# A change to a kernel

A Trainium2 kernel in raw Bass for eight cores. Each change is traced through the code before it is run; then its result is given, and at the end why.

## The inputs

From the reference program:

~~~python
kernel_name = 'mk_vit_tower_postln_d1_tok_img768_r4_0d0924'
~~~

The reference program's inputs, by name, type and shape, before any split over the cores:

~~~text
x: float32 [64, 3, 96, 96]
L0_tok_w: float32 [192, 3, 16, 16]
L0_tok_b: float32 [192]
L0_attn_ln_w: float32 [192]
L0_attn_ln_b: float32 [192]
L0_attn_mf_in_w: float32 [768, 192]
L0_attn_mf_conv_w: float32 [384, 4]
L0_attn_mf_conv_b: float32 [384]
L0_attn_mf_xproj_w: float32 [44, 384]
L0_attn_mf_dt_w: float32 [384, 12]
L0_attn_mf_dt_b: float32 [384]
L0_attn_mf_A_log: float32 [384, 16]
L0_attn_mf_D: float32 [384]
L0_attn_mf_out_w: float32 [192, 384]
L0_attn_mb_in_w: float32 [768, 192]
L0_attn_mb_conv_w: float32 [384, 4]
L0_attn_mb_conv_b: float32 [384]
L0_attn_mb_xproj_w: float32 [44, 384]
L0_attn_mb_dt_w: float32 [384, 12]
L0_attn_mb_dt_b: float32 [384]
L0_attn_mb_A_log: float32 [384, 16]
L0_attn_mb_D: float32 [384]
L0_attn_mb_out_w: float32 [192, 384]
L0_attn_proj_w: float32 [192, 384]
L0_attn_proj_b: float32 [192]
L0_ffn_phi: float32 [192, 64, 1]
L0_ffn_scale: float32 [1]
L0_ffn_w1: float32 [64, 192, 768]
L0_ffn_b1: float32 [64, 768]
L0_ffn_w2: float32 [64, 768, 192]
L0_ffn_b2: float32 [64, 192]
~~~

## The kernel

This version passes the check below. Parts that the changes do not touch are left out, as marked.

~~~python
import concourse.bass as bass
from concourse import mybir
from contextlib import ExitStack
F32, BF16 = mybir.dt.float32, mybir.dt.bfloat16
ALU = mybir.AluOpType
ACT = mybir.ActivationFunctionType
AX = mybir.AxisListType
CORES = 8
ALL_IMAGES, COLORS, SIDE, PATCH = 64, 3, 96, 16
GRID = SIDE // PATCH
M = GRID * GRID
IMAGES = ALL_IMAGES // CORES
T = IMAGES * M
# ... lines 14 to 21 left out
CH = DI // 128
W = CH * T
HALF = W // 2
C_ROWS = 3
NS, DR = 16, 12
BC = 2 * NS
SPLIT = 3 * BC
XD = SPLIT + DR
BLK = 2 * M
NBLK = T // BLK
EXPERTS, HID = 64, 768
# ... lines 33 to 46 left out
BANK = 512
PACK128 = {"conv_w": 2 * CH * 4, "conv_b": 2 * CH, "dt_b": 2 * CH, "d_skip": 2 * CH, "a_log": 2 * CH * NS}
# ... lines 49 to 59 left out
def allocate(nc, stack, buffers, shapes, dtype=F32):
    for name, shape in shapes.items():
        buffers[name] = stack.enter_context(nc.sbuf_tensor(name, shape, dtype))[:]
def semaphores(nc, stack, names):
    return [stack.enter_context(nc.semaphore(name)) for name in names.split()]
def bank(mem, k, cols=BANK, rows=128, off=0):
    return mem.psum[0:rows, k * BANK + off:k * BANK + off + cols]
def two_banks(mem, k, cols, rows=128):
    return mem.psum[0:rows, k * BANK:(k + 2) * BANK].rearrange("p (a t) -> p a t", a=2)[:, :, 0:cols]
# ... lines 69 to 74 left out
def row_stats(nc, mem, ve, rows_of, made=None, first=1):
# ... lines 76 to 85 left out
def normalise(nc, mem, ve, chain, rows_in, rows_out, std_ready, count, normed):
    ve.wait_ge(std_ready, count)
    chain.settle(ve, nc.vector.reciprocal(mem.rstd, mem.rstd))
    for i in range(NBLK):
        step = nc.vector.tensor_scalar(rows_out(i), rows_in(i), mem.moments[:, i, 0:1], mem.rstd[:, i:i + 1],
                                       ALU.subtract, ALU.mult)
# ... lines 92 to 105 left out
def patch_stage(nc, mem, w, loaded):
    with ExitStack() as stack:
        (w_loaded, row_loaded, ident_steps, prep, turned_w, kept_w, ws_made, ws_kept, high_made, rest_made, pool_rest_made, mid_made,
         low_made, acc_made, acc_used, own_used, chain_sem, spread, top, quantised, var_ready, std_ready, normed, cols_made,
         cols_kept, mixed, mix_kept, squared, phi_sums, phi_root, a_exp) = semaphores(
            nc, stack, " ".join("p_" + x for x in (
                "w_loaded row_loaded ident prep turned_w kept_w ws_made ws_kept high_made rest_made pool_rest_made mid_made "
                "low_made acc_made acc_used own_used chain spread top quantised var std normed cols_made "
                "cols_kept mixed mix_kept squared phi_sums phi_root a_exp").split()))
        x_loaded = semaphores(nc, stack, " ".join(f"p_x_loaded{p}" for p in range(PIECES)))
        tok_loaded = semaphores(nc, stack, "p_tok_loaded0 p_tok_loaded1")
        rows = [(mem.tok_ab, w["tok_ab"]), (mem.b_row, w["tok_b"].broadcast_to([BLK, D]))]
        loads = [(mem.packout, w["packout"]), (mem.pack96, w["pack96"]), (mem.pack128, w["pack128"]), (mem.xproj_wT, w["xproj_wT"]),
                 (mem.dt_wT[SPLIT:XD], w["dt_wT"]), (mem.proj_bias, w["proj_b"].broadcast_to([BLK, D])),
                 (mem.phi_scale, w["scale"].broadcast_to([DH, 1])), (mem.b1T, w["b1T"]), (mem.b2, w["b2"])]
# ... lines 121 to 137 left out
        with nc.Block() as block:
# ... lines 139 to 153 left out
            def _(pool):
# ... lines 155 to 158 left out
                step.settle(pool, nc.gpsimd.memset(mem.pick, 0.0))
                for k in range(3):
                    step.settle(pool, nc.gpsimd.affine_select(out=mem.pick, in_=mem.pick, compare_op=ALU.not_equal, fill=1.0,
# ... lines 162 to 167 left out
                nc.gpsimd.tensor_tensor(mem.phi_sq, mem.phi, mem.phi, ALU.mult).then_inc(squared, 1)
                pool.wait_ge(quantised, 1)
                step.settle(pool, nc.gpsimd.tensor_tensor(mem.h2, mem.h, mem.h, ALU.add))
                nc.gpsimd.tensor_tensor(mem.h2, mem.h2, mem.proj_bias.unsqueeze(1).broadcast_to([BLK, NBLK, D]), ALU.add)
            @block.scalar
            def _(act):
                def high(p):
# ... lines 175 to 177 left out
                    nc.scalar.activation(part(0, p), mem.x[p], ACT.Copy).then_inc(high_made, 1)
                def middle(p):
# ... lines 180 to 183 left out
                    nc.scalar.activation(part(1, p), mem.x[p], ACT.Copy).then_inc(mid_made, 1)
                def keep_mix(k):
                    act.wait_ge(mixed, k + 1)
                    nc.scalar.activation(mem.mix_wT[:, k // CH, k % CH, :], bank(mem, k % 2, D), ACT.Copy).then_inc(mix_kept, 1)
                high(0)
                for k, (at, chunks, chans) in enumerate(((6, slice(0, 4), slice(0, WIDE)), (7, slice(4, KC), slice(0, WIDE)),
                                                         (5, slice(0, KC), slice(WIDE, D)))):
                    act.wait_ge(turned_w, k + 1)
                    dst = mem.tok_wT[:, chunks, chans]
                    nc.scalar.activation(dst, bank(mem, at, dst.shape[1] * dst.shape[2]).rearrange("p (a m) -> p a m", a=dst.shape[1]),
                                         ACT.Copy).then_inc(kept_w, 1)
# ... lines 195 to 197 left out
                nc.scalar.activation(mem.ws_row, bank(mem, 4, D, BLK), ACT.Copy).then_inc(ws_kept, 1)
# ... lines 199 to 218 left out
            def _(ve):
# ... lines 220 to 226 left out
                def own_features():
                    ve.wait_ge(acc_made, 1)
                    ve.wait_ge(ws_kept, 1)
                    for k in range(2):
                        at = chain.add(nc.vector.tensor_tensor(mem.h[:, 2 * k:2 * k + 2, :], token_rows(k),
                                                               mem.ws_row.unsqueeze(1).broadcast_to([BLK, 2, D]), ALU.mult))
                    ve.wait_ge(row_loaded, 16 * len(rows))
                    ve.wait_ge(chain.sem, at)
                    nc.vector.tensor_tensor(mem.h, mem.h, mem.b_row.unsqueeze(1).broadcast_to([BLK, NBLK, D]), ALU.add).then_inc(own_used, 1)
# ... lines 236 to 246 left out
                for half in range(2):
# ... lines 248 to 250 left out
                    chain.settle(ve, nc.vector.tensor_scalar(scale, peak, 1.0 / QMAX, 1e-12, ALU.mult, ALU.add))
                    chain.settle(ve, nc.vector.reciprocal(inverse, scale))
                    chain.settle(ve, nc.vector.tensor_scalar(raw, raw, inverse, ROUND, ALU.mult, ALU.add))
# ... lines 254 to 270 left out
                for k in range(2):
                    at = chain.add(nc.vector.tensor_scalar(mem.ends[:, :, k], mem.ends[:, :, k], mem.wq_scale[:, k:k + 1],
                                                           mem.tok_ab[:, k:k + 1], ALU.mult, ALU.add))
# ... lines 274 to 280 left out
                chain.settle(ve, nc.vector.tensor_scalar(mem.q_scale, bank(mem, 6, 1, BLK, 256), 1.0 / QMAX, 1e-12, ALU.mult, ALU.add))
                chain.settle(ve, nc.vector.reciprocal(mem.q_inv, mem.q_scale))
                chain.settle(ve, nc.vector.tensor_scalar(mem.h, mem.h, mem.q_inv, ROUND, ALU.mult, ALU.add))
                chain.settle(ve, nc.vector.tensor_scalar(mem.h, mem.h, ROUND, QMAX, ALU.subtract, ALU.min))
                nc.vector.tensor_scalar(mem.h, mem.h, -QMAX - 1.0, mem.q_scale, ALU.max, ALU.mult).then_inc(quantised, 1)
                ve.wait_ge(quantised, 1)
                chain.settle(ve, row_stats(nc, mem, ve, lambda i: mem.h[:, i, :]))
                layernorm_scale(nc, mem, ve, chain, var_ready)
                normalise(nc, mem, ve, chain, lambda i: mem.h[:, i, :], lambda i: mem.hn[:, i, :], std_ready, 1, normed)
                ve.wait_ge(phi_root, 1)
                chain.settle(ve, nc.vector.tensor_scalar(mem.phi_n2, mem.phi_n2, 1e-12, None, ALU.max))
                chain.settle(ve, nc.vector.reciprocal(mem.phi_n2, mem.phi_n2))
                for half in range(2):
                    nc.vector.scalar_tensor_tensor(mem.phin[:, half], mem.phi.rearrange("p (a n) -> p a n", a=2)[:, half],
                                                   mem.phi_scale, mem.phi_n2, ALU.mult, ALU.mult)
                ve.wait_ge(a_exp, 1)
                nc.vector.tensor_scalar(mem.a_neg, mem.a_neg, -1.0, None, ALU.mult)
            @block.tensor
            def _(pe):
                def mix(k):
                    d, c = k // CH, k % CH
                    if k >= 2:
                        pe.wait_ge(mix_kept, k - 1)
                    for half in range(2):
                        q = 2 * d + half
                        last = nc.tensor.matmul(bank(mem, k % 2, D), mem.out_w[:, q * DI + c * 128:q * DI + (c + 1) * 128],
                                                mem.proj_wT[:, q * D:(q + 1) * D], start=half == 0, stop=half == 1)
                    last.then_inc(mixed, 1)
                pe.wait_ge(ident_steps, 2)
                pe.wait_ge(prep, 2)
                for kc in range(KC):
                    last = nc.tensor.transpose(bank(mem, 6 + kc // 4, 128, 128, kc % 4 * 128), mem.tok_raw[:, 0, kc * 128:(kc + 1) * 128], mem.ident)
                    if kc in (3, KC - 1):
                        last.then_inc(turned_w, 1)
                pe.wait_ge(prep, 3)
                for kc in range(KC):
                    last = nc.tensor.transpose(bank(mem, 5, NARROW, 128, kc * NARROW), mem.tok_raw[0:NARROW, 1, kc * 128:(kc + 1) * 128],
                                               mem.ident[0:NARROW, 0:NARROW])
                last.then_inc(turned_w, 1)
                nc.tensor.matmul(bank(mem, 4, WIDE, BLK), mem.wq_scale[:, 0:1].broadcast_to([128, BLK]), mem.ident,
                                 start=True, stop=True, skip_group_check=True)
                nc.tensor.matmul(bank(mem, 4, NARROW, BLK, WIDE), mem.wq_scale[0:NARROW, 1:2].broadcast_to([NARROW, BLK]),
                                 mem.ident[0:NARROW, 0:NARROW], start=False, stop=True, skip_group_check=True).then_inc(ws_made, 1)
                pe.wait_ge(kept_w, 3)
                for p in range(PIECES):
                    if p == 3:
                        pe.wait_ge(ws_kept, 1)
                    if p > 4:
                        pe.wait_ge(acc_used, p - 4)
                    for kind, ready in enumerate((high_made, mid_made, low_made)):
                        pe.wait_ge(ready, p + 1)
                        x = part(kind, p).rearrange("p (k t) -> p k t", k=KC)
                        for kc in range(KC):
                            first, final = kind == 0 and kc == 0, kind == 2 and kc == KC - 1
                            if p == 0:
                                for i in range(NBLK):
                                    last = nc.tensor.matmul(token_rows(i // 2)[:, i % 2], x[:, kc, i * BLK:(i + 1) * BLK], mem.tok_wT[:, kc, :],
                                                            start=first and i % 2 == 0, stop=final, skip_group_check=True)
                                continue
                            wide, narrow = features(p)
                            nc.tensor.matmul(wide, mem.tok_wT[:, kc, 0:WIDE], x[:, kc, :], start=first, stop=final, skip_group_check=True)
                            for h in range(2):
                                last = nc.tensor.matmul(narrow[h * NARROW:(h + 1) * NARROW], mem.tok_wT[:, kc, WIDE:D],
                                                        x[:, kc, h * HALF_PIECE:(h + 1) * HALF_PIECE], start=False, stop=final, skip_group_check=True)
                    last.then_inc(acc_made, 1)
                pe.wait_ge(w_loaded, 16 * len(loads))
                pe.wait_ge(own_used, 1)
                for k in range(CH):
                    mix(k)
                pe.wait_ge(top, 1)
                nc.tensor.transpose(bank(mem, 6, 128, 1), mem.one_max, mem.ident).then_inc(spread, 1)
                pe.wait_ge(top, 2)
                nc.tensor.matmul(bank(mem, 6, 1, BLK, 256), mem.ones[0:1, 0:BLK], mem.top_max, start=True, stop=True).then_inc(spread, 1)
                pe.wait_ge(squared, 1)
                for half in range(2):
                    last = nc.tensor.matmul(bank(mem, 7, EXPERTS, DH), mem.ones[0:DH, 0:DH],
                                            mem.phi_sq[:, half * EXPERTS:(half + 1) * EXPERTS], start=half == 0, stop=half == 1)
                last.then_inc(phi_sums, 1)
                for k in range(CH, 2 * CH):
                    mix(k)
                pe.wait_ge(quantised, 1)
                hold_clock(nc, mem, 7, 24)
                pe.wait_ge(normed, 2)
                for half in range(2):
                    for i in range(NBLK):
                        last = nc.tensor.transpose(bank(mem, 2 + half, BLK, DH, i * BLK), mem.hn[:, i, half * DH:(half + 1) * DH],
# ... lines 367 to 373 stand in the diff
           + [("dt", 1, c) for c in range(CH)])
READERS = {("u", 0): "v", ("u", 1): "v", ("z", 0): "a", ("z", 1): "a", ("xd", 0): "v", ("xd", 1): "v", ("dt", 0): "av", ("dt", 1): "v"}
def mixer_stage(nc, mem, w, loaded):
    with ExitStack() as stack:
        (made, act_freed, ve_freed, conv_started, conv_done, tap_chain, silu_done, xd_kept, high_kept, split_ready, exp_done, err_done, less_error,
         logged, sized, dt0_ready, dt1_ready, dtu0_ready, dtu1_ready, skip_ready, b_made, c_made, c_kept, decayed, in_made,
         scanned, z_made, last_z_made, y_added, y_whole, zeroed, gated, out_made, ve_chain, rest_made) = semaphores(
            nc, stack, " ".join("m_" + x for x in (
                "made act_freed ve_freed conv_started conv_done tap_chain silu xd_kept high_kept split_ready exp err less_error "
                "logged sized dt0_ready dt1_ready dtu0_ready dtu1_ready skip b_made c_made c_kept decayed in_made "
                "scanned z_made last_z y_added y_whole zeroed gated out_made ve_chain rest").split()))
        UNITS = 2 * NS
        def job(*what):
            return PRELUDE.index(what)
        def job_bank(*what):
            return (job(*what) + 6) % 8
        def freed(j, engine):
            return sum(engine in READERS[kind, d] for kind, d, _ in PRELUDE[:j + 1])
        def chunk(tile, c):
            return tile[:, c * T:(c + 1) * T]
        def chunks(tile):
            return tile.rearrange("p (c t) -> p c t", c=CH)
        def images(tile):
            return tile.rearrange("p (b t) -> p b t", t=M)
        def half(tile, a):
            return tile[:, a * HALF:(a + 1) * HALF]
        def t_exp(d):
            return mem.flow[2 * d]
        def t_one(d):
# ... lines 403 to 408 stand in the diff
                sp.wait_ge(made, len(PRELUDE))
                for pair in range(EARLY, EARLY + MIDDLE):
                    load_pair(sp, mem, w, pair, loaded)
                sp.wait_ge(gated, 2)
                load_w1(sp, mem, w, EARLY + MIDDLE, loaded)
            @block.tensor
            def _(pe):
                def project(j):
                    kind, d, c = PRELUDE[j]
                    if j >= 8:
                        pe.wait_ge(act_freed, freed(j - 8, "a"))
                        pe.wait_ge(ve_freed, freed(j - 8, "v"))
                    out = bank(mem, job_bank(kind, d, c), T)
                    if kind in "uz":
                        col = (c + (CH if kind == "z" else 0)) * 128
                        for part in range(2):
                            at = (2 * d + part) * 2 * DI + col
                            last = nc.tensor.matmul(out, mem.in_wT[:, at:at + 128], mem.hT[:, part, :], start=part == 0, stop=part == 1)
                    elif kind == "xd":
                        pe.wait_ge(silu_done, (d + 1) * CH)
                        for k in range(CH):
                            at = (d * CH + k) * XD
                            last = nc.tensor.matmul(out[0:XD], mem.xproj_wT[:, at:at + XD], chunk(mem.u[d], k), start=k == 0, stop=k == CH - 1)
                    else:
                        pe.wait_ge(xd_kept, d + 1)
                        last = nc.tensor.matmul(out, mem.dt_wT[SPLIT:XD, d * DI + c * 128:d * DI + (c + 1) * 128], mem.xd[d][SPLIT:XD],
                                                start=True, stop=True)
                    last.then_inc(made, 1)
# ... lines 437 to 451 stand in the diff
                    if u < UNITS - 1:
                        pe.wait_ge(z_made, u + 1)
                    for a in range(2):
                        if u == UNITS - 1:
                            pe.wait_ge(last_z_made, CH - 1 + a)
                        last = nc.tensor.matmul(bank(mem, Y_BANK[d] + a, HALF), mem.ident, half(mem.flow[u % 4], a), start=u == 0, stop=n == NS - 1)
                        if n == NS - 1:
                            last.then_inc(y_whole, 1)
                    if n < NS - 1:
                        last.then_inc(y_added, 1)
                def add_skip(d, a):
                    pe.wait_ge(skip_ready, d * CH + CH - 1 + a)
                    nc.tensor.matmul(bank(mem, Y_BANK[d] + a, HALF), mem.ident, half(mem.gated[d], a), start=d == 1, stop=False)
                def residual(i):
                    pe.wait_ge(gated, 1)
                    nc.tensor.matmul(out_psum(i), mem.ident[0:BLK, 0:BLK], mem.h2[:, i, :], start=i % 2 == 0, stop=False, skip_group_check=True)
                def out_product(d, c, i):
                    pe.wait_ge(gated, 2 * d + (1 if c == 0 else 2))
                    step = nc.tensor.matmul(out_psum(i), mem.gated[d][:, c * T + i * BLK:c * T + (i + 1) * BLK],
                                            mem.mix_wT[:, d, c, :], start=False,
                                            stop=d == 1 and c == CH - 1, skip_group_check=True)
                    return step
                def first_output(k):
                    if k < NBLK:
                        residual(k)
                    elif k < (1 + CH) * NBLK:
                        out_product(0, *divmod(k - NBLK, NBLK))
                for j in range(len(PRELUDE)):
                    project(j)
                pe.wait_ge(act_freed, freed(job("z", 1, CH - 1), "a"))
# ... lines 482 to 499 stand in the diff
                        add_skip(*divmod(SKIP_UNITS.index(u), 2))
                    if u == 5:
                        hold_clock(nc, mem, Y_BANK[1], 4)
                    if NS + 1 < u < UNITS - 1:
                        first_output(u - NS - 2)
                add_y(UNITS - 1)
                for k in range(NS - 3, (1 + CH) * NBLK):
                    first_output(k)
                for i in range(NBLK):
                    out_product(1, 0, i)
                for i in range(NBLK):
                    for c in range(1, CH):
                        step = out_product(1, c, i)
                    if i % 2 == 1:
                        step.then_inc(out_made, 1)
            @block.scalar
            def _(act):
                def start_conv(d, c):
                    act.wait_ge(made, job("u", d, c) + 1)
                    nc.scalar.activation(chunk(mem.u[d], c), bank(mem, job_bank("u", d, c), T), ACT.Identity,
                                         bias=mem.conv_b[:, d * CH + c:d * CH + c + 1],
                                         scale=mem.conv_w[:, (d * CH + c) * 4 + 3:(d * CH + c) * 4 + 4]).then_inc(conv_started, 1)
                def silu_channels(d):
                    for c in range(CH):
                        act.wait_ge(conv_done, d * CH + c + 1)
                        nc.scalar.activation(chunk(mem.u[d], c), chunk(mem.u[d], c), ACT.Silu).then_inc(silu_done, 1)
                def silu_gate(d, c):
                    act.wait_ge(made, job("z", d, c) + 1)
                    nc.scalar.activation(chunk(mem.gate[d], c), bank(mem, job_bank("z", d, c), T), ACT.Silu).then_inc(act_freed, 1)
                def keep_xd(d):
                    act.wait_ge(made, job("xd", d, 0) + 1)
                    xd_psum = bank(mem, job_bank("xd", d, 0), T, XD)
                    nc.scalar.activation(mem.xd[d][SPLIT:XD], xd_psum[SPLIT:XD], ACT.Copy).then_inc(xd_kept, 1)
                    nc.scalar.activation(mem.split[d], xd_psum[0:SPLIT], ACT.Copy).then_inc(high_kept, 1)
                def skip(d, c):
                    act.wait_ge((dtu0_ready, dtu1_ready)[d], 1)
                    nc.scalar.activation(chunk(mem.gated[d], c), chunk(mem.u[d], c), ACT.Copy,
                                         scale=mem.d_skip[:, d * CH + c:d * CH + c + 1]).then_inc(skip_ready, 1)
                def sizes():
                    for c in range(CH):
                        act.wait_ge(made, job("dt", 0, c) + 1)
                        nc.scalar.activation(chunk(t_exp(0), c), bank(mem, job_bank("dt", 0, c), T), ACT.Abs,
                                             bias=mem.dt_b[:, c:c + 1]).then_inc(act_freed, 1)
                def exp_sizes(d):
                    if d == 0:
                        act.wait_ge(act_freed, freed(job("dt", 0, CH - 1), "a"))
                    else:
                        act.wait_ge(sized, CH)
                    nc.scalar.activation(t_exp(d), t_exp(d), ACT.Exp, scale=(-1.0, 1.0)[d]).then_inc(exp_done, 1)
                def log_sizes(d):
                    act.wait_ge(err_done, d + 1)
                    nc.scalar.activation(t_one(d), t_one(d), ACT.Ln).then_inc(logged, 1)
                def decay(u):
                    d, n = divmod(u, NS)
                    act.wait_ge((dt0_ready, dt1_ready)[d], 1)
                    if n < 2:
                        act.wait_ge(zeroed, 2 * d + n + 1)
                    live = slice(1, M) if d == 0 else slice(0, M - 1)
                    if u >= 2:
                        act.wait_ge(scanned, u - 1)
                    for c in range(CH):
                        at = (d * CH + c) * NS + n
                        last = nc.scalar.activation(images(chunk(mem.decay[u % 2], c))[:, :, live], images(chunk(mem.dt[d], c))[:, :, live],
                                                    ACT.Exp, scale=mem.a_neg[:, at:at + 1])
                    last.then_inc(decayed, 1)
                def keep_c(u):
# ... lines 566 to 572 stand in the diff
                        start_conv(d, c)
                silu_channels(0)
                silu_gate(0, 0)
                silu_gate(0, 1)
                keep_xd(0)
                silu_gate(0, 2)
                silu_channels(1)
                sizes()
                silu_gate(1, 0)
                keep_xd(1)
                silu_gate(1, 1)
                silu_gate(1, 2)
                act.preload_act_table(ACT.Exp)
                exp_sizes(0)
                exp_sizes(1)
                nc.scalar.activation(mem.dt[1], mem.dt[1], ACT.Relu).then_inc(rest_made, 1)
                for d in range(2):
                    log_sizes(d)
                decay(0)
                for u in range(UNITS):
                    if u < UNITS - 1:
                        decay(u + 1)
                    keep_c(u)
                    if 6 <= u < 6 + 2 * CH:
                        skip(*divmod(u - 6, CH))
                act.preload_act_table(ACT.Sqrt)
            @block.gpsimd
            def _(pool):
                def z(u):
                    pool.wait_ge(scanned, u + 1)
                    pool.wait_ge(c_kept, u + 1)
                    nc.gpsimd.tensor_tensor(chunks(mem.flow[u % 4]), chunks(mem.flow[u % 4]),
                                            mem.c_row[u % C_ROWS].unsqueeze(1).broadcast_to([128, CH, T]), ALU.mult).then_inc(z_made, 1)
                for k in range(2):
                    nc.gpsimd.memset(images(mem.decay[k])[:, :, 0:1], 0.0).then_inc(zeroed, 1)
                for d in range(2):
                    pool.wait_ge(err_done, d + 1)
                    if d == 0:
                        pool.wait_ge(ve_freed, freed(job("dt", 0, CH - 1), "v"))
                    else:
                        pool.wait_ge(rest_made, 1)
                    nc.gpsimd.tensor_tensor(mem.dt[d], mem.dt[d], t_exp(d), ALU.subtract).then_inc(less_error, 1)
                pool.wait_ge(logged, 2)
                pool.wait_ge(less_error, 2)
                nc.gpsimd.tensor_tensor(mem.dt[1], mem.dt[1], t_one(1), ALU.add).then_inc(dt1_ready, 1)
                for u in range(UNITS - 1):
                    z(u)
                    if u == 4:
                        pool.wait_ge(dt1_ready, 1)
                        nc.gpsimd.tensor_tensor(mem.dtu[1], mem.dt[1], mem.u[1], ALU.mult).then_inc(dtu1_ready, 1)
            @block.vector
            def _(ve):
                chain, tap = Tally(ve_chain), Tally(tap_chain)
                def taps(d):
                    tap_at = [0] * CH
                    for c, k in ((0, 1), (0, 2), (1, 1), (0, 3), (1, 2), (2, 1), (1, 3), (2, 2), (2, 3)):
                        if k == 1:
                            ve.wait_ge(conv_started, d * CH + c + 1)
                        else:
                            ve.wait_ge(tap.sem, tap_at[c])
                        tile, raw = images(chunk(mem.u[d], c)), images(bank(mem, job_bank("u", d, c), T))
                        now, then = (slice(k, M), slice(0, M - k)) if d == 0 else (slice(0, M - k), slice(k, M))
                        at = (d * CH + c) * 4 + 3 - k
                        step = nc.vector.scalar_tensor_tensor(tile[:, :, now], raw[:, :, then], mem.conv_w[:, at:at + 1],
                                                              tile[:, :, now], ALU.mult, ALU.add)
                        if k < 3:
                            tap_at[c] = tap.add(step)
                        else:
                            step.then_inc(conv_done, 1)
                            ve.wait_ge(conv_done, d * CH + c + 1)
                            ve.sem_inc(ve_freed, 1)
                def split_rest(d):
                    mid, low = slice(BC, 2 * BC), slice(2 * BC, SPLIT)
                    ve.wait_ge(high_kept, d + 1)
                    nc.vector.tensor_tensor(mem.xd[d][0:SPLIT], bank(mem, job_bank("xd", d, 0), T, SPLIT), mem.split[d],
                                            ALU.subtract).then_inc(ve_freed, 1)
                    ve.wait_ge(ve_freed, freed(job("xd", d, 0), "v"))
                    nc.vector.tensor_copy(mem.split[d][mid], mem.xd[d][mid])
                    chain.settle(ve, nc.vector.tensor_copy(mem.split[d][low], mem.xd[d][low]))
                    nc.vector.tensor_tensor(mem.split[d][low], mem.xd[d][low], mem.split[d][low], ALU.subtract).then_inc(split_ready, 1)
                def biased_size(c):
                    ve.wait_ge(made, job("dt", 1, c) + 1)
                    nc.vector.tensor_scalar(chunk(mem.dt[1], c), bank(mem, job_bank("dt", 1, c), T), mem.dt_b[:, CH + c:CH + c + 1], None,
                                            ALU.add).then_inc(ve_freed, 1)
                def less_size(c):
                    ve.wait_ge(ve_freed, freed(job("dt", 1, c), "v"))
                    nc.vector.scalar_tensor_tensor(chunk(t_exp(1), c), chunk(mem.dt[1], c), -1.0, chunk(mem.dt[1], c),
                                                   ALU.mult, ALU.min).then_inc(sized, 1)
                def rest_of_size(c):
                    ve.wait_ge(act_freed, freed(job("dt", 0, c), "a"))
                    nc.vector.tensor_scalar(chunk(mem.dt[0], c), bank(mem, job_bank("dt", 0, c), T), mem.dt_b[:, c:c + 1], 0.0,
                                            ALU.add, ALU.max).then_inc(ve_freed, 1)
                def one_plus_exp(d):
                    ve.wait_ge(exp_done, d + 1)
                    chain.settle(ve, nc.vector.tensor_scalar(t_one(d), t_exp(d), 1.0, None, ALU.add))
                    nc.vector.scalar_tensor_tensor(t_exp(d), t_one(d), 1.0, t_exp(d), ALU.subtract, ALU.subtract).then_inc(err_done, 1)
                def state_in(u):
                    d, n = divmod(u, NS)
# ... lines 671 to 676 stand in the diff
                        else:
# ... lines 678 to 691 stand in the diff
                    nc.vector.tensor_tensor(half(mem.gated[d], a), bank(mem, Y_BANK[d] + a, HALF), half(mem.gate[d], a), ALU.mult).then_inc(gated, 1)
                taps(0)
                taps(1)
                split_rest(0)
                for c in range(CH):
                    rest_of_size(c)
                split_rest(1)
                biased_size(0)
                biased_size(1)
                less_size(0)
                biased_size(2)
                less_size(1)
                less_size(2)
                one_plus_exp(0)
                one_plus_exp(1)
                ve.wait_ge(logged, 1)
                ve.wait_ge(less_error, 1)
                nc.vector.tensor_tensor(mem.dt[0], mem.dt[0], t_one(0), ALU.add).then_inc(dt0_ready, 1)
                ve.wait_ge(dt0_ready, 1)
                nc.vector.tensor_tensor(mem.dtu[0], mem.dt[0], mem.u[0], ALU.mult).then_inc(dtu0_ready, 1)
                for u in range(UNITS):
                    state_in(u)
                    if u in (NS - 1, NS):
                        ve.wait_ge(scanned, u)
                        nc.vector.memset(images(mem.decay[(u - 1) % 2])[:, :, M - 1:M], 0.0).then_inc(zeroed, 1)
                    scan(u)
                    if u in (NS + 2, NS + 3):
                        gate(0, u - NS - 2)
                ve.wait_ge(scanned, UNITS)
                ve.wait_ge(c_kept, UNITS)
                for c in range(CH):
                    tile = chunk(mem.flow[(UNITS - 1) % 4], c)
                    nc.vector.tensor_tensor(tile, tile, mem.c_row[(UNITS - 1) % C_ROWS], ALU.mult).then_inc(last_z_made, 1)
                for a in range(2):
                    gate(1, a)
                row_stats(nc, mem, ve, out_psum, out_made, 1)
SUM_BANK = 0
def sums(mem, i):
    return bank(mem, SUM_BANK + i // 2, D, BLK, (i % 2) * D)
C_TURNED_BANK = 7
def lay_wide(nc, mem, pairs):
    wide = bank(mem, 2, NBLK * 2 * EXPERTS).rearrange("p (a e i n) -> p e n a i", a=NBLK, e=2, i=2)
    for e in range(2):
        last = nc.vector.tensor_copy(mem.xs[:, pairs, 2 * e, e * IMAGES:(e + 1) * IMAGES].rearrange("p n (a i) -> p n a i", i=2), wide[:, e, pairs])
    return last
def lay_narrow(nc, mem, pairs):
    narrow = bank(mem, 3, NBLK * EXPERTS).rearrange("p (a i n) -> p n a i", a=NBLK, i=2)
    for e in range(2):
        half = slice(e * 64, (e + 1) * 64)
        last = nc.scalar.activation(mem.xs[half, pairs, 1, e * IMAGES:(e + 1) * IMAGES].rearrange("p n (a i) -> p n a i", i=2),
                                    narrow[half, pairs], ACT.Copy)
    return last
def route_stage(nc, mem, w, loaded):
    with ExitStack() as stack:
        (chain_sem, var_ready, std_ready, normed, xn_ready, xn_turned, xn_kept, l_made, lc_made,
         tok_shift, tok_exp, slot_shift, slot_exp, d_ready, d_turned, d_masked, mask_made, c_ready, xs_made) = semaphores(
            nc, stack, " ".join("r_" + x for x in (
                "chain var std normed xn_ready xn_turned xn_kept l_made lc_made tok_shift tok_exp slot_shift "
                "slot_exp d_ready d_turned d_masked mask_made c_ready xs_made").split()))
        turn_psum = [bank(mem, 2 + half, T, DH) for half in range(2)]
        lT_psum = bank(mem, 4, T, EXPERTS)
        lc_psum = bank(mem, 5, NBLK * EXPERTS, BLK).rearrange("p (a n) -> p a n", a=NBLK)
        d_psum = bank(mem, 6, NBLK * EXPERTS, BLK).rearrange("p (a n) -> p a n", a=NBLK)
        c_psum = bank(mem, C_TURNED_BANK, T, EXPERTS)
        with nc.Block() as block:
            @block.sync
            def _(sp):
                for pair in range(EARLY + MIDDLE + 1, SLOTS):
                    load_w1(sp, mem, w, pair, loaded)
                for pair in range(EARLY + MIDDLE, SLOTS):
                    load_w2(sp, mem, w, pair, loaded)
                sp.wait_ge(lc_made, 1)
                load_w1(sp, mem, w, SLOTS, loaded)
            @block.gpsimd
            def _(pool):
                step = Tally(mask_made)
                step.settle(pool, nc.gpsimd.memset(mem.mask[:, 0:1], 0.0))
                step.settle(pool, nc.gpsimd.memset(mem.mask[0:M, 0:1], 1.0))
                step.settle(pool, nc.gpsimd.tensor_scalar(mem.mask[:, 1:2], mem.mask[:, 0:1], -1.0, 1.0, ALU.mult, ALU.add))
                step.settle(pool, nc.gpsimd.memset(mem.owner4, 0.0))
# ... lines 772 to 777 left out
            def _(ve):
# ... lines 779 to 781 left out
                chain.settle(ve, nc.vector.scalar_tensor_tensor(mem.norm, mem.rstd, 1e-12, mem.norm, ALU.mult, ALU.max))
                chain.settle(ve, nc.vector.reciprocal(mem.norm, mem.norm))
                for i in range(NBLK):
                    nc.vector.tensor_scalar(mem.xn[:, i, :], sums(mem, i), mem.moments[:, i, 0:1], mem.norm[:, i:i + 1],
                                            ALU.subtract, ALU.mult).then_inc(xn_ready, 1)
                chain.settle(ve, nc.vector.reciprocal(mem.rstd, mem.rstd))
                for i in range(NBLK):
                    last = nc.vector.tensor_scalar(mem.h2[:, i, :], sums(mem, i), mem.moments[:, i, 0:1], mem.rstd[:, i:i + 1],
                                                   ALU.subtract, ALU.mult)
# ... lines 791 to 793 left out
                over_tokens = mem.tok_stat.unsqueeze(2).broadcast_to([EXPERTS, IMAGES, M])
                over_slots = mem.slot_stat.unsqueeze(2).broadcast_to([BLK, NBLK, EXPERTS])
# ... lines 796 to 804 left out
                nc.vector.tensor_tensor(eT, eT, over_tokens, ALU.mult).then_inc(d_ready, 1)
# ... lines 806 to 810 left out
                for i in range(2):
                    nc.vector.tensor_scalar(mem.d_pair[:, :, :, i, :], d_psum.rearrange("p a (n e) -> p a e n", e=2), mem.mask[:, i:i + 1],
                                            None, ALU.mult).then_inc(d_masked, 1)
                nc.vector.tensor_tensor(mem.c_soft, lc_psum, over_slots, ALU.mult).then_inc(c_ready, 1)
# ... lines 815 to 817 left out
            def _(act):
# ... lines 819 to 821 left out
                for half in range(2):
                    act.wait_ge(xn_turned, half + 1)
                    nc.scalar.activation(mem.xnT[:, half, :], turn_psum[half], ACT.Copy).then_inc(xn_kept, 1)
# ... lines 825 to 871 left out
def expert_stage(nc, mem, w, out, loaded):
    with ExitStack() as stack:
        (up_made, copied, turned, biased, hidden_ready, down_made, ys_kept, share_made, share_kept, summed, chain_sem,
         var_ready, std_ready, normed, sent, wide_laid, narrow_laid, c_kept) = semaphores(
            nc, stack, " ".join("e_" + x for x in (
                "up_made copied turned biased hidden down_made ys_kept share_made share_kept summed chain var std normed sent wide_laid narrow_laid c_kept").split()))
        HALF_HID = HID // 2
        with nc.Block() as block:
# ... lines 880 to 904 left out
            def _(pe):
                def up(g):
# ... lines 907 to 913 left out
                    for a in range(2):
                        pair = 2 * g + a
                        for k in range(3):
                            for hh in range(2):
                                row = 32 * (2 * a + hh)
                                at = k * HID + hh * HALF_HID
                                last = nc.tensor.matmul(bank(mem, UP_BANK + g % 2, HALF_HID)[row:row + 2 * IMAGES], mem.xs[:, pair, k, :],
                                                        mem.w1_slots[pair % W1_SLOTS][:, at:at + HALF_HID], start=k == 0, stop=k == 2)
                        last.then_inc(up_made, 1)
                def share(g):
                    if g == 0:
                        pe.wait_ge(c_kept, 1)
# ... lines 926 to 928 left out
                    for e in range(4):
                        pick = mem.ident[0:EXPERTS, 4 * g + e:4 * g + e + 1].broadcast_to([EXPERTS, 32])
                        last = nc.tensor.matmul(bank(mem, SHARE_BANK, T)[32 * e:32 * (e + 1)], pick, mem.cT, start=True, stop=True)
# ... lines 932 to 954 left out
                def down_chunks(g, chunks):
                    for c in chunks:
# ... lines 957 to 990 left out
            def _(act):
# ... lines 992 to 996 left out
                def keep_ys(g):
# ... lines 998 to 1000 left out
                    nc.scalar.activation(mem.ys, bank(mem, DOWN_BANK, D), ACT.Copy).then_inc(ys_kept, 1)
                lay_narrow(nc, mem, slice(2, PAIRS)).then_inc(narrow_laid, 1)
                nc.scalar.activation(mem.cT, bank(mem, C_TURNED_BANK, T, EXPERTS), ACT.Copy).then_inc(c_kept, 1)
# ... lines 1004 to 1011 left out
            def _(ve):
                chain = Tally(chain_sem)
                lay_wide(nc, mem, slice(2, PAIRS)).then_inc(wide_laid, 1)
                for g in range(FOURS):
# ... lines 1016 to 1022 left out
                    for hh in range(2):
                        for a in range(2):
# ... lines 1025 to 1027 left out
                            nc.vector.tensor_tensor(dst.rearrange("p t (e b) -> p t e b", e=2), src.rearrange("p t (e b) -> p t e b", e=2),
                                                    b1.unsqueeze(3).broadcast_to([128, 3, 2, IMAGES]), ALU.add).then_inc(biased, 1)
# ... lines 1030 to 1032 left out
                    nc.vector.tensor_tensor(mem.share.rearrange("p (b t) -> p b t", t=M), bank(mem, SHARE_BANK, T).rearrange("p (b t) -> p b t", t=M),
                                            mem.owner.unsqueeze(2).broadcast_to([128, IMAGES, M]), ALU.mult).then_inc(share_kept, 1)
# ... lines 1035 to 1037 left out
def build(nc, w, out):
    buffers = {}
    with ExitStack() as stack:
        buffers["psum"] = stack.enter_context(nc.psum_tensor("psum", [128, 8 * BANK], F32))[:]
# ... lines 1042 to 1057 left out
        allocate(nc, mixer, buffers, {"dt0": [128, W], "dtu0": [128, W], "gate0": [128, W]})
        assert 3 * W >= W1_COLS
        allocate(nc, mixer, buffers, {
            "pack128": [128, sum(PACK128.values())], "a_neg": [128, 2 * CH * NS], "mix_wT": [128, 2, CH, D], "dtu1": [128, W]})
        allocate(nc, mixer, buffers, {"pick": [SPLIT, BC]}, BF16)
# ... lines 1063 to 1074 left out
        with ExitStack() as during:
            names = ("u0", "u1", "decay0", "decay1", "flow0", "flow1", "flow2", "flow3", "dt1", "gate1")
            allocate(nc, during, buffers, {**{x: [128, W] for x in names}, **{f"c_row{i}": [128, T] for i in range(C_ROWS)}})
            allocate(nc, during, buffers, {"split0": [SPLIT, T], "split1": [SPLIT, T]}, BF16)
        for x, n in (("u", 2), ("decay", 2), ("flow", 4), ("dt", 2), ("dtu", 2), ("gate", 2), ("c_row", C_ROWS), ("split", 2)):
# ... lines 1080 to 1099 left out
        mem = type("Memory", (), buffers)
# ... lines 1101 to 1156 left out
~~~

## The check

Each version is built for the chip and then run in the instruction-level simulator with its race detector on. The run must end, and the outputs must be finite and agree with the reference within bounds. A version can fail by a data race, a semaphore race, a deadlock, NaN or inf, wrong values, a read of memory that it has not written, or a refusal by the build. The simulator fills memory that was never written with NaN and refuses most reads of bytes that still belong to an earlier tile. The race detector takes semaphore waits and drains, with what follows from them, as order. Queue order serves between TensorE's matmuls and transposes, except in the row-tile case below; on another engine it does not order a compute instruction's write after an earlier compute instruction's read, whatever the distance. It also counts as data races, when nothing orders them, two engines on one PSUM bank and 32-partition quadrant, reads included; two matmuls from different row tiles of one tiling mode into one bank and quadrant; and two Pool instructions in which different Q7 cores both read or both write the same 16 partitions, the cores being counted from each operand's start partition. A wait on an engine's compute instruction covers its earlier compute instructions. Most reads of SBUF or PSUM bytes last written under another tensor's name are refused, padding included.

## Change 1, to the kernel above

~~~diff
--- before.py
+++ after.py
@@ -367,7 +367,7 @@
                                                    mem.ident[0:BLK, 0:BLK])
                     last.then_inc(cols_made, 1)
                 hold_clock(nc, mem, 7, 4)
-Y_BANK, B_BANK, C_BANK = (0, 6), 2, 4
+Y_BANK, B_BANK, C_BANK, IN_BANK = (0, 6), 2, 3, 4
 SKIP_UNITS = (8, 10, 12, 14)
 PRELUDE = ([("u", d, c) for d in range(2) for c in range(CH)] + [("z", 0, 0), ("z", 0, 1), ("xd", 0, 0), ("z", 0, 2)]
            + [("dt", 0, c) for c in range(CH)] + [("z", 1, 0), ("xd", 1, 0), ("z", 1, 1), ("z", 1, 2)]
@@ -403,6 +403,8 @@
             return mem.flow[2 * d + 1]
         def out_psum(i):
             return bank(mem, i // 2, D, BLK, (i % 2) * D)
+        def in_psum():
+            return mem.psum[:, IN_BANK * BANK:IN_BANK * BANK + W]
         with nc.Block() as block:
             @block.sync
             def _(sp):
@@ -437,15 +439,15 @@
                 def spread_b(u):
                     d, n = divmod(u, NS)
                     pe.wait_ge(split_ready, d + 1)
-                    if u >= 2:
-                        pe.wait_ge(in_made, u - 1)
-                    nc.tensor.matmul(bank(mem, B_BANK + u % 2, T), mem.pick[:, n:n + 1].broadcast_to([SPLIT, 128]), mem.split[d],
+                    if u >= 1:
+                        pe.wait_ge(in_made, u)
+                    nc.tensor.matmul(bank(mem, B_BANK, T), mem.pick[:, n:n + 1].broadcast_to([SPLIT, 128]), mem.split[d],
                                      start=True, stop=True).then_inc(b_made, 1)
                 def spread_c(u):
                     d, n = divmod(u, NS)
-                    if u >= 2:
-                        pe.wait_ge(c_kept, u - 1)
-                    nc.tensor.matmul(bank(mem, C_BANK + u % 2, T), mem.pick[:, NS + n:NS + n + 1].broadcast_to([SPLIT, 128]), mem.split[d],
+                    if u >= 1:
+                        pe.wait_ge(c_kept, u)
+                    nc.tensor.matmul(bank(mem, C_BANK, T), mem.pick[:, NS + n:NS + n + 1].broadcast_to([SPLIT, 128]), mem.split[d],
                                      start=True, stop=True).then_inc(c_made, 1)
                 def add_y(u):
                     d, n = divmod(u, NS)
@@ -482,18 +484,17 @@
                 hold_clock(nc, mem, job_bank("z", 1, CH - 1), 40)
                 pe.wait_ge(act_freed, freed(job("z", 1, 1), "a"))
                 pe.wait_ge(ve_freed, freed(job("z", 1, 1), "v"))
-                for u in range(2):
-                    spread_b(u)
-                    spread_c(u)
+                spread_b(0)
+                spread_c(0)
                 hold_clock(nc, mem, job_bank("z", 1, CH - 1), 30)
                 for u in range(UNITS):
-                    if u + 2 < UNITS:
-                        spread_b(u + 2)
+                    if u + 1 < UNITS:
+                        spread_b(u + 1)
                     if u == 1:
                         pe.wait_ge(act_freed, freed(len(PRELUDE) - 1, "a"))
                         pe.wait_ge(ve_freed, freed(len(PRELUDE) - 1, "v"))
-                    if u + 2 < UNITS:
-                        spread_c(u + 2)
+                    if u + 1 < UNITS:
+                        spread_c(u + 1)
                     if u > 0:
                         add_y(u - 1)
                     if u in SKIP_UNITS:
@@ -566,7 +567,7 @@
                     act.wait_ge(c_made, u + 1)
                     if u >= C_ROWS:
                         act.wait_ge(z_made, u - C_ROWS + 1)
-                    nc.scalar.activation(mem.c_row[u % C_ROWS], bank(mem, C_BANK + u % 2, T), ACT.Copy).then_inc(c_kept, 1)
+                    nc.scalar.activation(mem.c_row[u % C_ROWS], bank(mem, C_BANK, T), ACT.Copy).then_inc(c_kept, 1)
                 act.preload_act_table(ACT.Silu)
                 for d in range(2):
                     for c in range(CH):
@@ -671,6 +672,13 @@
                     if n == 0:
                         ve.wait_ge((dtu0_ready, dtu1_ready)[d], 1)
                     ve.wait_ge(b_made, u + 1)
+                    if u >= 1:
+                        ve.wait_ge(scanned, u)
+                    row = bank(mem, B_BANK, T).unsqueeze(1).broadcast_to([128, CH, T])
+                    nc.vector.tensor_tensor(chunks(in_psum()), chunks(mem.dtu[d]), row, ALU.mult).then_inc(in_made, 1)
+                def scan(u):
+                    ve.wait_ge(in_made, u + 1)
+                    ve.wait_ge(decayed, u + 1)
                     if u >= 4:
                         if (u - 4) % NS == NS - 1:
                             ve.wait_ge(y_whole, 2)
@@ -678,14 +686,9 @@
                             ve.wait_ge(y_added, u - 3 - (u - 4) // NS)
                     if u == 2:
                         ve.wait_ge(dt1_ready, 1)
-                    row = bank(mem, B_BANK + u % 2, T).unsqueeze(1).broadcast_to([128, CH, T])
-                    nc.vector.tensor_tensor(chunks(mem.flow[u % 4]), chunks(mem.dtu[d]), row, ALU.mult).then_inc(in_made, 1)
-                def scan(u):
-                    ve.wait_ge(in_made, u + 1)
-                    ve.wait_ge(decayed, u + 1)
                     order = slice(None, None, 1) if u < NS else slice(W - 1, None, -1)
                     tile = mem.flow[u % 4]
-                    nc.vector.tensor_tensor_scan(tile[:, order], mem.decay[u % 2][:, order], tile[:, order], 0.0,
+                    nc.vector.tensor_tensor_scan(tile[:, order], mem.decay[u % 2][:, order], in_psum()[:, order], 0.0,
                                                  ALU.mult, ALU.add).then_inc(scanned, 1)
                 def gate(d, a):
                     ve.wait_ge(y_whole, 2 * d + a + 1)
~~~

### Trace

1. Inventory of the diff.
 - Constants: `C_BANK` goes from 4 to 3, and `IN_BANK` = 4 is new.
 - `in_psum()` is new: PSUM columns 2048 to 2048+W.
 - `spread_b`: always bank 2, with wait `in_made >= u` for u >= 1.
 - `spread_c`: always bank 3, with wait `c_kept >= u`.
 - PE start and loop: one spread ahead instead of two.
 - `keep_c`: reads bank 3.
 - `state_in`: output moves from `mem.flow[u % 4]` to `in_psum()`, and gains wait `scanned >= u`.
 - `scan`: receives the `y_whole`/`y_added` and `dt1_ready` waits, and reads `in_psum()` while writing `flow`.

2. Sizes and banks. M = 36, T = 8*36 = 288. The tap list runs c = 0..2, so CH = 3, W = 864 and HALF = 432. `in_psum()` covers columns 2048..2911: all of bank 4 and 352 columns of bank 5. Y uses 0,1 and 6,7. B is 2, C is 3. The four areas are disjoint and all lie below 4096.

3. Are the new operands legal? `state_in` takes `dtu` from SBUF and `row` from PSUM bank 2, so one tensor input is in PSUM; the output is F32 in PSUM. `scan` takes `decay` from SBUF and `in_psum()` from PSUM, again one, and writes SBUF. The Trainium skill's PSUM page allows VectorE at most one tensor input from PSUM and wants 4-byte writes; both hold. Chunk 1 (288..575) crosses the bank line at 512. The one-bank limit there is stated for a matmul output, and the advanced-details page allows one instruction to read several banks; a VectorE write that crosses the bank line is left as a doubt. Addresses within a partition are contiguous, so the bytes are plain. All operands start at partition 0.

4. Who last used banks 2 to 5 in the prelude? `job_bank` = (j+6)%8. Job 12 (dt,0,2) is bank 2, 13 (z,1,0) bank 3, 14 (xd,1) bank 4, 15 (z,1,1) bank 5; jobs 16 to 19 take 6, 7, 0, 1. PE waits `act_freed` and `ve_freed` up to `freed(15, ...)` before `spread_b(0)`. VE's first write to banks 4 and 5 follows `b_made >= 1`, which PE raises after those waits, so ACT's `silu_gate(1,1)` read of bank 5 is covered. ACT's two `keep_xd(1)` reads of bank 4 precede `high_kept` 2, waited by VE. VE's own bank 4 read is closed by `ve.wait_ge(ve_freed, freed(job("xd", d, 0), "v"))`.

5. Does single buffering of B race? `spread_b(1)` waits `in_made >= 1`: state_in(0) has finished reading bank 2. For u = 16, `in_made >= 16` is state_in(15); for u = 31, 31 is state_in(30). VE reads after `b_made >= u+1`. C: `spread_c(u)` waits `c_kept >= u`, so keep_c(u-1) is done with bank 3, and ACT reads after `c_made >= u+1`. Neither pair overlaps.

6. Single buffering of the scan input on VE. Queue order does not protect a write after a read here. state_in(1) overwrites banks 4 and 5 read by scan(0); `ve.wait_ge(scanned, u)` gives `scanned >= 1`. The read after write in scan(u) has `in_made >= u+1`. At u = 31 the values are 31 and 32. No other printed mixer access touches banks 4 or 5 during the loop.

7. Flow tiles: is a moved wait lost? The first writer of `flow[u % 4]` is now scan(u). scan(4) waits `y_added >= 1`, add_y(0), which itself waited `z_made >= 1`; so both the Pool and PE accesses are finished. scan(19): (15)%16 == 15, hence `y_whole >= 2`, add_y(15). scan(20): 20-3-1 = 16, and add_y(16) is the sixteenth `y_added` increment. scan(31) waits 27, add_y(27). The moved waits stand before the scan.

8. Flow tiles as temporaries. flow0 = t_exp(0): Pool's subtraction is behind `less_error >= 1`, waited before dt0. flow1 = t_one(0): read by the dt0 addition, waited with `dt0_ready`. flow2 and flow3 are read by Pool and by ACT's log before `dt1_ready`, which scan(2) waits; scan(3) follows it. The aliases stay safe.

9. Could the shorter lookahead deadlock? PE trip u stops at `in_made >= u+1`, i.e. state_in(u), which needs b_made u+1 (issued in trip u-1) and scan(u-1). scan(u-1) needs add_y(u-5), while PE has issued up to add_y(u-2). Trip 0: state_in(0) needs only b_made 1 and dtu0. spread_c(u+1) needs keep_c(u), behind decay(u+1), which needs scan(u-1), and z(u-3). All lie earlier.

10. The direction change. decay(16) waits `zeroed >= 3`, from VE's memset after state_in(15) and `scanned >= 15`. PE trip 15 issues spread_b(16) after `in_made >= 16`, then waits c_kept 16 = keep_c(15), behind decay(16). VE needs nothing further from PE for that memset. decay(17) needs `zeroed >= 4`, after state_in(16), whose b_made 17 was issued before that C wait. No cycle. Skips: trip 14 wants `skip_ready >= 6`, set in ACT trip 11, after keep_c(11), which PE trip 10 fed.

11. Did the old lookahead hide an order now gone? `residual(2)` at u = 20 starts bank 1 with only `gated >= 1`, while gate(0,1) reads bank 1 after scan(19). Before, spread_b(22) waited `in_made >= 21`. Now spread_b(21) also waits 21, state_in(20), which is queued behind gate(0,1); a wait on a compute instruction covers its engine's earlier compute instructions. The threshold per trip is unchanged, so this order survives.

12. The tail. Trip 30 issues spread_b(31) on `in_made >= 31`; trip 31 issues none. b_made and c_made reach 32 in total, matching state_in(31) and keep_c(31). VE then waits `scanned` 32 and `c_kept` 32. `hold_clock` bodies are left out; their bank arguments are 6, outside 2 to 5.

13. Values. The product dtu*B is the same fp32 number, merely stored in PSUM; the reversed slice applies to output, decay and input alike, and all 864 columns are written before each scan. The new names resolve in scope.

14. Weighing: no fault found. The riskiest new access is state_in(u) overwriting banks 4 and 5 after scan(u-1), closed by `ve.wait_ge(scanned, u)`. The remaining doubt is a builder objection to a VectorE write that crosses a bank. The forecast is a pass.

Verdict before the run: it passes the check (chance of passing: 89 in 100).

### Result

The version passed the check. It also gave the right result on a Trainium2 chip.

## Why change 1 passed

A near version failed with a data race:

~~~text
RaceCondition: Single-core race (core 0)
WRITE(psum) without proper synchronization with prior op READ(psum) which is DVE instruction #134, but this WRITE is only synchronized with DVE instructions through #133.
Prior Instruction I-2001 : DVE TensorScalarPtr wait:S[m_decayed]>=1 out=[dt.float32@flow0_set:[[864, 128], [1, 864]]] in=[dt.float32@decay0_set:[[864, 128], [1, 864]], 0, dt.float32@psum_set+2048:[[4096, 128], [1, 864]]] op0=AluOpType.mult reverse0=False op1=AluOpType.add reverse1=False apply_transpose=False is_tensor_scalar_addr=False is_scalar_tensor_tensor=True is_tensor_tensor_scan=True negate_second_output=False  update:S[m_scanned]++1
[cut]
~~~

From that version to this one:

~~~diff
--- before.py
+++ after.py
@@ -673,4 +673,6 @@
                         ve.wait_ge((dtu0_ready, dtu1_ready)[d], 1)
                     ve.wait_ge(b_made, u + 1)
+                    if u >= 1:
+                        ve.wait_ge(scanned, u)
                     row = bank(mem, B_BANK, T).unsqueeze(1).broadcast_to([128, CH, T])
                     nc.vector.tensor_tensor(chunks(in_psum()), chunks(mem.dtu[d]), row, ALU.mult).then_inc(in_made, 1)
~~~

The riskiest change is the scan input. It used to rotate over four SBUF tiles `mem.flow[u % 4]` and now has one PSUM area, columns 2048 to 2911, which every `state_in(u)` rewrites. `scan(u-1)` reads that same area on the same engine. The check's stated rule decides the case: outside TensorE, queue order does not order a compute instruction's write after an earlier compute instruction's read. `ve.wait_ge(scanned, u)`, placed before the multiply into `in_psum()`, supplies the order; for u = 1 it waits for scan(0).

The near version lacks only that wait. Its message names as the read a scan with `dt.float32@psum_set+2048` as input, `flow0_set` as output and `wait:S[m_decayed]>=1`, so it is scan(0). The write is cut from the message; it is likely state_in(1). Being synchronized only through #133 fits the code: state_in(1) waits `b_made >= 2`, and `spread_b(1)` waited `in_made >= 1`. That chain reaches state_in(0), likely #133, but not scan(0), #134.

In the kernel before the change, state_in(1) wrote flow1 while scan(0) used flow0. A flow tile was reused only after the `y_added` or `y_whole` wait, which now stands in `scan`. The near version on a chip: not run.

The trace in hindsight. The forecast was right. Step 6 decided it: it named state_in(1) against scan(0) and closed the pair with `scanned >= 1`, the wait whose removal raised the race. Recounted and holding: job banks 2 to 5 in step 4, the waits 1, 16 and 27 on `y_added` and 2 on `y_whole` in step 7, and `skip_ready >= 6` in step 10. Step 3's doubt about a VectorE write crossing from bank 4 into bank 5 is settled: the build accepted it and the chip run gave the right result. Step 12 relied on `hold_clock`, whose body is left out, and took only its printed bank argument.

To carry over. When rotating buffers between two instructions of one engine other than TensorE are replaced by a single one, look for a wait that covers the last reader, or an explicit drain, before each rewrite. A chain that reaches only the previous writer, here through `in_made` and `b_made`, does not cover the reader.
